# Batch loop of all five engine programs (SP, Pool, Act, DVE, PE) written out in Python instead of as run-time loops, with the PSUM claim bookkeeping adjusted

A Trainium2 kernel in raw Bass, reviewed for correctness before it was run.

## The reference

~~~python
import numpy as np
import jax
import jax.numpy as jnp
def _softmax(x, axis=-1):
    return jax.nn.softmax(x, axis=axis)
def _gelu(x):
    return jax.nn.gelu(x, approximate=True)
def _silu(x):
    return jax.nn.silu(x)
def _sigmoid(x):
    return jax.nn.sigmoid(x)
def _layernorm(x, axis=-1, eps=1e-05):
    m = jnp.mean(x, axis=axis, keepdims=True)
    v = jnp.var(x, axis=axis, keepdims=True)
    return (x - m) / jnp.sqrt(v + eps)
def _scatter_add(tgt, idx, src, axis=0):
    return tgt.at[idx].add(src)
def _segment_sum(src, seg, n):
    return jax.ops.segment_sum(src, seg, n)
kernel_name = 'mk_xattn_ffn_d2_seqx_r4_38396b'
def setup_inputs(seed: int=0):
    np.random.seed(seed)
    _w = jnp.asarray
    def _rec_inputs():
        import jax
        import jax.numpy as jnp
        _rk = jax.random.key(seed)
        x = -0.0002928 + 1 * jax.random.normal(jax.random.fold_in(_rk, 1), (64, 128, 256), jnp.float32)
        _lenS = 128 - jax.random.randint(jax.random.fold_in(_rk, 7), (64,), 0, max(1, 128 // 4) + 1, jnp.int32)
        _lenS2 = 128 - jax.random.randint(jax.random.fold_in(_rk, 8), (64,), 0, max(1, 128 // 4) + 1, jnp.int32)
        _ctx_1024P = jax.random.normal(jax.random.fold_in(_rk, 11), (64, 16, 256), jnp.float32)
        _ctx_1024c = jax.random.dirichlet(jax.random.fold_in(_rk, 511), 0.3 * jnp.ones((16,), jnp.float32), (64, 128))
        _ctx_1024t = jnp.einsum('bsk,bkd->bsd', _ctx_1024c, _ctx_1024P)
        _ctx_1024t = _ctx_1024t * jax.lax.rsqrt(jnp.mean(jnp.square(_ctx_1024t)) + 1e-12) * 0.953939
        ctx_1024 = -1.39393e-06 + 0.999914 * (_ctx_1024t + 0.3 * jax.random.normal(jax.random.fold_in(_rk, 611), (64, 128, 256), jnp.float32))
        _validS = jnp.arange(128)[None, :] < _lenS[:, None]
        _validS2 = jnp.arange(128)[None, :] < _lenS2[:, None]
        _causal = jnp.tril(jnp.ones((128, 128), dtype=bool))
        mask_Bx1xSxS2_if1 = jnp.where(jnp.ones((64, 1, 128, 128), dtype=bool), 1, 0).astype(jnp.int32)
        return (x, ctx_1024, _lenS2, mask_Bx1xSxS2_if1)
    x, ctx_1024, _lenS2, mask_Bx1xSxS2_if1 = _rec_inputs()
    def _L0_xattn_setup():
        import jax, jax.numpy as jnp
        import numpy as np
        D_MODEL = 256
        H = 16
        D_K = D_MODEL // H
        NEG_INF = -1000000000.0
        key = jax.random.key(seed)
        ks = jax.random.split(key, 12)
        B, S = (2, 512)
        scale = 1.0 / np.sqrt(D_MODEL)
        inp = {'q': jax.random.normal(ks[0], (B, S, D_MODEL), dtype=jnp.float32), 'k': jax.random.normal(ks[1], (B, S, D_MODEL), dtype=jnp.float32), 'v': jax.random.normal(ks[2], (B, S, D_MODEL), dtype=jnp.float32), 'mask': jnp.ones((B, 1, S, S), dtype=jnp.int32), 'w_q': jax.random.normal(ks[3], (D_MODEL, D_MODEL), dtype=jnp.float32) * scale, 'b_q': jnp.zeros((D_MODEL,), dtype=jnp.float32), 'w_k': jax.random.normal(ks[4], (D_MODEL, D_MODEL), dtype=jnp.float32) * scale, 'b_k': jnp.zeros((D_MODEL,), dtype=jnp.float32), 'w_v': jax.random.normal(ks[5], (D_MODEL, D_MODEL), dtype=jnp.float32) * scale, 'b_v': jnp.zeros((D_MODEL,), dtype=jnp.float32), 'w_o': jax.random.normal(ks[6], (D_MODEL, D_MODEL), dtype=jnp.float32) * scale, 'b_o': jnp.zeros((D_MODEL,), dtype=jnp.float32)}
        return inp
    _L0_xattn_all = _L0_xattn_setup()
    _L0_xattn_in = {k: v for k, v in _L0_xattn_all.items() if k in ('w_q', 'b_q', 'w_k', 'b_k', 'w_v', 'b_v', 'w_o', 'b_o')}
    del _L0_xattn_all
    def _L0_ffn_setup():
        import jax, jax.numpy as jnp
        import numpy as np
        EPS = 1e-05
        def _quantize(W):
            gamma = jnp.mean(jnp.abs(W))
            return jnp.clip(jnp.round(W / (gamma + EPS)), -1.0, 1.0)
        key = jax.random.key(seed)
        k_x, k_w1, k_b1, k_w2, k_b2 = jax.random.split(key, 5)
        n_embd = 256
        d_ff = 4 * n_embd
        B, S = (4, 1024)
        bound1 = 1.0 / np.sqrt(n_embd)
        bound2 = 1.0 / np.sqrt(d_ff)
        x = jax.random.normal(k_x, (B, S, n_embd), dtype=jnp.float32)
        W1 = jax.random.uniform(k_w1, (d_ff, n_embd), jnp.float32, -bound1, bound1)
        b1 = jax.random.uniform(k_b1, (d_ff,), jnp.float32, -bound1, bound1)
        W2 = jax.random.uniform(k_w2, (n_embd, d_ff), jnp.float32, -bound2, bound2)
        b2 = jax.random.uniform(k_b2, (n_embd,), jnp.float32, -bound2, bound2)
        return {'x': x, 'W1': W1, 'b1': b1, 'W2': W2, 'b2': b2}
    _L0_ffn_all = _L0_ffn_setup()
    _L0_ffn_in = {k: v for k, v in _L0_ffn_all.items() if k in ('W1', 'b1', 'W2', 'b2')}
    del _L0_ffn_all
    def _L1_xattn_setup():
        import jax, jax.numpy as jnp
        import numpy as np
        import math
        NEG = -1000000.0
        key = jax.random.key(seed)
        ks = jax.random.split(key, 8)
        B, S, D = (4, 512, 256)
        std = 1.0 / math.sqrt(D)
        return {'queries': jax.random.normal(ks[0], (B, S, D), jnp.float32), 'keys': jax.random.normal(ks[1], (B, S, D), jnp.float32), 'values': jax.random.normal(ks[2], (B, S, D), jnp.float32), 'valid_len': jax.random.randint(ks[3], (B,), 1, S, dtype=jnp.int64 if jax.config.jax_enable_x64 else jnp.int32), 'W_q': jax.random.normal(ks[4], (D, D), jnp.float32) * std, 'W_k': jax.random.normal(ks[5], (D, D), jnp.float32) * std, 'W_v': jax.random.normal(ks[6], (D, D), jnp.float32) * std, 'W_o': jax.random.normal(ks[7], (D, D), jnp.float32) * std}
    _L1_xattn_all = _L1_xattn_setup()
    _L1_xattn_in = {k: v for k, v in _L1_xattn_all.items() if k in ('W_q', 'W_k', 'W_v', 'W_o')}
    del _L1_xattn_all
    def _L1_ffn_setup():
        import jax, jax.numpy as jnp
        import numpy as np
        E = 8
        D = 256
        DO = 256
        R = 64
        H = 64
        B, T = (8, 512)
        key = jax.random.key(seed)
        ks = jax.random.split(key, 12)
        s = lambda k, shape, fan: jax.random.normal(k, shape, jnp.float32) / np.sqrt(fan)
        return {'x': jax.random.normal(ks[0], (B, T, D), jnp.float32), 'W_base': s(ks[1], (D, DO), D), 'b_base': jnp.zeros((DO,), jnp.float32), 'Wd1': s(ks[2], (E, D, H), D), 'bd1': jnp.zeros((E, H), jnp.float32), 'Wd2': s(ks[3], (E, H, D), H), 'bd2': jnp.zeros((E, D), jnp.float32), 'Wa_down': s(ks[4], (E, D, R), D), 'ba_down': jnp.zeros((E, R), jnp.float32), 'Wa_up': s(ks[5], (E, R, DO), R), 'ba_up': jnp.zeros((E, DO), jnp.float32)}
    _L1_ffn_all = _L1_ffn_setup()
    _L1_ffn_in = {k: v for k, v in _L1_ffn_all.items() if k in ('W_base', 'b_base', 'Wd1', 'bd1', 'Wd2', 'bd2', 'Wa_down', 'ba_down', 'Wa_up', 'ba_up')}
    del _L1_ffn_all
    return {'x': x, 'ctx_1024': ctx_1024, '_lenS2': _lenS2, 'mask_Bx1xSxS2_if1': mask_Bx1xSxS2_if1, 'L0_xattn_w_q': _L0_xattn_in['w_q'], 'L0_xattn_b_q': _L0_xattn_in['b_q'], 'L0_xattn_w_k': _L0_xattn_in['w_k'], 'L0_xattn_b_k': _L0_xattn_in['b_k'], 'L0_xattn_w_v': _L0_xattn_in['w_v'], 'L0_xattn_b_v': _L0_xattn_in['b_v'], 'L0_xattn_w_o': _L0_xattn_in['w_o'], 'L0_xattn_b_o': _L0_xattn_in['b_o'], 'L0_ffn_W1': _L0_ffn_in['W1'], 'L0_ffn_b1': _L0_ffn_in['b1'], 'L0_ffn_W2': _L0_ffn_in['W2'], 'L0_ffn_b2': _L0_ffn_in['b2'], 'L1_xattn_W_q': _L1_xattn_in['W_q'], 'L1_xattn_W_k': _L1_xattn_in['W_k'], 'L1_xattn_W_v': _L1_xattn_in['W_v'], 'L1_xattn_W_o': _L1_xattn_in['W_o'], 'L1_ffn_W_base': _L1_ffn_in['W_base'], 'L1_ffn_b_base': _L1_ffn_in['b_base'], 'L1_ffn_Wd1': _L1_ffn_in['Wd1'], 'L1_ffn_bd1': _L1_ffn_in['bd1'], 'L1_ffn_Wd2': _L1_ffn_in['Wd2'], 'L1_ffn_bd2': _L1_ffn_in['bd2'], 'L1_ffn_Wa_down': _L1_ffn_in['Wa_down'], 'L1_ffn_ba_down': _L1_ffn_in['ba_down'], 'L1_ffn_Wa_up': _L1_ffn_in['Wa_up'], 'L1_ffn_ba_up': _L1_ffn_in['ba_up']}
def reference(x, ctx_1024, _lenS2, mask_Bx1xSxS2_if1, L0_xattn_w_q, L0_xattn_b_q, L0_xattn_w_k, L0_xattn_b_k, L0_xattn_w_v, L0_xattn_b_v, L0_xattn_w_o, L0_xattn_b_o, L0_ffn_W1, L0_ffn_b1, L0_ffn_W2, L0_ffn_b2, L1_xattn_W_q, L1_xattn_W_k, L1_xattn_W_v, L1_xattn_W_o, L1_ffn_W_base, L1_ffn_b_base, L1_ffn_Wd1, L1_ffn_bd1, L1_ffn_Wd2, L1_ffn_bd2, L1_ffn_Wa_down, L1_ffn_ba_down, L1_ffn_Wa_up, L1_ffn_ba_up):
    import jax
    import jax.numpy as jnp
    def _L0_xattn_ref(q, k, v, mask, w_q, b_q, w_k, b_k, w_v, b_v, w_o, b_o):
        import jax, jax.numpy as jnp
        import numpy as np
        D_MODEL = 256
        H = 16
        D_K = D_MODEL // H
        NEG_INF = -1000000000.0
        B, S, _ = q.shape
        query = q @ w_q + b_q
        key_p = k @ w_k + b_k
        value = v @ w_v + b_v
        def split(x):
            return x.reshape(B, S, H, D_K).transpose(0, 2, 1, 3)
        query, key_p, value = (split(query), split(key_p), split(value))
        scores = jnp.einsum('bhqd,bhkd->bhqk', query, key_p) / jnp.sqrt(jnp.asarray(D_K, dtype=query.dtype))
        scores = jnp.where(mask == 0, NEG_INF, scores)
        attn = jax.nn.softmax(scores, axis=-1)
        out = jnp.einsum('bhqk,bhkd->bhqd', attn, value)
        out = out.transpose(0, 2, 1, 3).reshape(B, S, H * D_K)
        return out @ w_o + b_o
    def _L0_ffn_ref(x, W1, b1, W2, b2):
        import jax, jax.numpy as jnp
        import numpy as np
        EPS = 1e-05
        def _quantize(W):
            gamma = jnp.mean(jnp.abs(W))
            return jnp.clip(jnp.round(W / (gamma + EPS)), -1.0, 1.0)
        Wq1 = _quantize(W1)
        Wq2 = _quantize(W2)
        h = jax.nn.relu(jnp.einsum('bsd,fd->bsf', x, Wq1) + b1)
        out = jnp.einsum('bsf,df->bsd', h, Wq2) + b2
        return out
    def _L1_xattn_ref(queries, keys, values, valid_len, W_q, W_k, W_v, W_o):
        import jax, jax.numpy as jnp
        import numpy as np
        import math
        NEG = -1000000.0
        NUM_HEADS = 16
        B, S, D = queries.shape
        hd = D // NUM_HEADS
        def split_heads(x):
            return x.reshape(B, -1, NUM_HEADS, hd).transpose(0, 2, 1, 3)
        q = split_heads(queries @ W_q.T)
        k = split_heads(keys @ W_k.T)
        v = split_heads(values @ W_v.T)
        scale = 1.0 / math.sqrt(hd)
        scores = jnp.einsum('bhqd,bhkd->bhqk', q, k) * scale
        kpos = jnp.arange(scores.shape[-1])
        pad_mask = kpos[None, None, None, :] >= valid_len[:, None, None, None]
        scores = jnp.where(pad_mask, NEG, scores)
        attn = jax.nn.softmax(scores, axis=-1)
        out = jnp.einsum('bhqk,bhkd->bhqd', attn, v)
        out = out.transpose(0, 2, 1, 3).reshape(B, -1, D)
        return out @ W_o.T
    def _L1_ffn_ref(x, W_base, b_base, Wd1, bd1, Wd2, bd2, Wa_down, ba_down, Wa_up, ba_up):
        import jax, jax.numpy as jnp
        import numpy as np
        E = 8
        D = 256
        DO = 256
        R = 64
        H = 64
        B, T = (8, 512)
        base = jnp.einsum('btd,do->bto', x, W_base) + b_base
        h = jax.nn.relu(jnp.einsum('btd,edh->ebth', x, Wd1) + bd1[:, None, None, :])
        recon = jnp.einsum('ebth,ehd->ebtd', h, Wd2) + bd2[:, None, None, :]
        losses = jnp.mean((recon - x[None]) ** 2, axis=(2, 3))
        idx = jnp.argmin(losses, axis=0)
        a = jax.nn.relu(jnp.einsum('btd,bdr->btr', x, Wa_down[idx]) + ba_down[idx][:, None, :])
        adapter_out = jnp.einsum('btr,bro->bto', a, Wa_up[idx]) + ba_up[idx][:, None, :]
        return base + adapter_out
    x = x + _L0_xattn_ref(_layernorm(x, axis=-1), ctx_1024, ctx_1024, mask_Bx1xSxS2_if1, L0_xattn_w_q, L0_xattn_b_q, L0_xattn_w_k, L0_xattn_b_k, L0_xattn_w_v, L0_xattn_b_v, L0_xattn_w_o, L0_xattn_b_o)
    x = x + _L0_ffn_ref(_layernorm(x, axis=-1), L0_ffn_W1, L0_ffn_b1, L0_ffn_W2, L0_ffn_b2)
    x = x + _L1_xattn_ref(_layernorm(x, axis=-1), ctx_1024, ctx_1024, _lenS2, L1_xattn_W_q, L1_xattn_W_k, L1_xattn_W_v, L1_xattn_W_o)
    x = x + _L1_ffn_ref(_layernorm(x, axis=-1), L1_ffn_W_base, L1_ffn_b_base, L1_ffn_Wd1, L1_ffn_bd1, L1_ffn_Wd2, L1_ffn_bd2, L1_ffn_Wa_down, L1_ffn_ba_down, L1_ffn_Wa_up, L1_ffn_ba_up)
    return x
_drawn_inputs = setup_inputs
def setup_inputs(seed=0):
    import zlib
    import numpy as np
    out = dict(_drawn_inputs(seed))
    spreads = {'L0_xattn_b_q': (0.0, 0.423),
     'L0_xattn_b_k': (0.0, 2.0),
     'L0_xattn_b_v': (0.0, 0.1),
     'L0_xattn_b_o': (0.0, 0.1),
     'L1_ffn_b_base': (0.0, 2.0),
     'L1_ffn_bd1': (0.0, 0.8),
     'L1_ffn_bd2': (0.0, 0.8),
     'L1_ffn_ba_down': (0.0, 2.0),
     'L1_ffn_ba_up': (0.0, 2.0)}
    factors = {'L0_ffn_b1': 8.0,
     'L0_ffn_b2': 183.411,
     'L1_xattn_W_q': 8.0,
     'L1_xattn_W_k': 8.0,
     'L1_xattn_W_v': 8.0,
     'L1_xattn_W_o': 8.0,
     'L1_ffn_W_base': 8.0,
     'L1_ffn_Wd1': 8.0,
     'L1_ffn_Wd2': 8.0,
     'L1_ffn_Wa_down': 8.0,
     'L1_ffn_Wa_up': 8.0}
    for name, (base, spread) in spreads.items():
        noise = np.random.default_rng([zlib.crc32(name.encode()), seed]).standard_normal(out[name].shape)
        drawn = base * np.exp(spread * noise) if base else spread * noise
        out[name] = jnp.asarray(drawn.astype(out[name].dtype))
    for name, factor in factors.items():
        out[name] = (out[name] * factor).astype(out[name].dtype)
    return out
~~~

## The kernel before

This version passed the check below.

Parts that the change does not touch are left out, as marked.

~~~python
from contextlib import ExitStack
import numpy as np
import concourse.bass as bass
from concourse import mybir
F32 = mybir.dt.float32
F16 = mybir.dt.float16
BF16 = mybir.dt.bfloat16
I32 = mybir.dt.int32
U32 = mybir.dt.uint32
ALU = mybir.AluOpType
ACT = mybir.ActivationFunctionType
AX = mybir.AxisListType
RADD = bass.bass_isa.ReduceOp.add
P = 128
B = 64
D = 256
KD = D // P
H = 16
HD = D // H
F = 1024
KF = F // P
E = 8
R = 64
CB = 4
NC = 2
IB = CB * NC
ITERS = B // IB
CT = CB * P
AW = KD * R + D + 1
UNITS = 2 * IB
UH = H // 2
PAIRS = H // 2
EARLY_K = (10, 14)
LAG = 3
EPS = 1e-5
HUGE = 3e38
ROUND = 1.5 * 2.0 ** 23
SCALE = 0.25
FILL = (-4e9, -4e6)
# ... lines 40 to 59 left out
def build(nc, x, ctx_in, lens, mask, wq0, bq0, wk0, bk0, wv0, bv0, wo0, bo0, w1t, b1, w2t, b2,
          wq1, wk1, wv1, wo1, w_base, wd1, bd1, wd2, bd2, adapters, out):
    with ExitStack() as ctx:
        def sb(name, shape, dt):
            return ctx.enter_context(nc.sbuf_tensor(name, shape, dt))
        def pb(name, shape):
            return ctx.enter_context(nc.psum_tensor(name, shape, F32))
        def sem(name):
            return ctx.enter_context(nc.semaphore(name))
# ... lines 69 to 132 left out
        S = [pb(f"psS{k}", [P, 1024]) for k in range(2)]
        T = [pb(f"psT{k}", [P, 512]) for k in range(2)]
        V = pb("psV", [P, 512])
        O = pb("psO", [P, 512])
# ... lines 137 to 189 left out
        STACK_K = 16 * 2 * 4 * 4
        STACK = STACK_K + 16 * 4 * 4
        GATHER = 16 * CB
# ... lines 193 to 212 left out
        WEIGHTS = [(ctx_w[:], rows(src)) for ctx_w, src in (
# ... lines 214 to 218 left out
                    (bd1s[:], bd1.rearrange("(m e) r -> (e r) m", e=2)),
                    (lens_i[:], lens.rearrange("(a n) -> a n", a=1).to_broadcast([P, B]))]
        WEIGHTS += [(wd1s[:, k], wd1[:, P * k:P * k + P, :].rearrange("e p r -> p e r")) for k in range(KD)]
        WEIGHTS += [(bd2s[:, :, k], bd2[:, P * k:P * k + P].rearrange("e p -> p e")) for k in range(KD)]
        WEIGHTS += [(wd2s[R * s:R * s + R, s:E:2, :], wd2[s:E:2].rearrange("e r d -> r e d")) for s in range(2)]
        N_W = len(WEIGHTS)
        N_ZEROS = 3
        block = ctx.enter_context(nc.Block())
        @block.sync
        def _(sp):
            n_ffn = 0
            for dst, src in ((w1_ld.rearrange("p (k f) -> p k f", k=KD), w1t.rearrange("(k p) f -> p k f", p=P)),
                             (w2_ld.rearrange("p (k d) -> p k d", k=KF), w2t.rearrange("(k p) d -> p k d", p=P))):
                sp.dma_start(dst, src).then_inc(ffn_w_loaded, 16)
                n_ffn += 1
            sp.wait_ge(zeros_set, N_ZEROS)
            with nc.allow_non_contiguous_dma(reason="biases, one or a few for each partition, once"):
                for dst, src in WEIGHTS:
                    sp.dma_start(dst, src).then_inc(w_loaded, 16)
            def load(b0):
                sp.dma_start(ctx_ld, cv[:, bass.ds(b0, IB), :]).then_inc(ctx_loaded, 16)
                sp.dma_start(x_ld, xv[:, bass.ds(b0, IB), :]).then_inc(x_loaded, 16)
                sp.dma_start(mask_ld, mv_dram[:, bass.ds(b0, IB), :]).then_inc(mask_loaded, 16)
            def stack(it, l, c, j):
                scores_ready.done(sp, it, UNITS * (l - 1) + 8 * c + 7)
                if j == 0:
                    if l:
                        ffn_ready.done(sp, it, 0)
                    else:
                        recon_ready.past(sp, it, NC * E - 1)
                qk_high.done(sp, it, part_index(l, c, j, KD - 1))
                qk_low.done(sp, it, part_index(l, c, j, KD - 1))
                for quad in range(4):
                    part = quad // 2 if j == 0 else quad % 2
                    src = packed[:, c, j, part].rearrange("p k t -> p (k t)")
                    for r in range(4):
                        if j == 0:
                            sp.dma_start(qst[32 * quad:32 * quad + 32, c, r].rearrange("p k t -> p (k t)"),
                                         src[32 * r:32 * r + 32]).then_inc(stacked[c], 16)
                        else:
                            for s in range(2):
                                row = 32 * quad + HD * s
                                sp.dma_start(kst[row:row + HD, c, r, s].rearrange("p k t -> p (k t)"),
                                             src[32 * r + HD * s:32 * r + HD * s + HD])\
                                    .then_inc(stacked[c], 16)
            load(0)
            stack(-1, 2, 0, 1)
            with sp.Fori(0, ITERS) as it:
                stack(it, 0, 0, 0)
                stack(it, 0, 1, 1)
                stack(it, 0, 1, 0)
                for c in range(NC):
                    stack(it, 1, c, 1)
                for c in range(NC):
                    stack(it, 1, c, 0)
                mixed_ready.done(sp, it, 2 * IB - 1)
                load((it + 1) % ITERS * IB)
                oproj_ready.done(sp, it, 2 * IB - 1)
                up_ready.past(sp, it, NC - 1)
                for c in range(NC):
                    for b in range(CB):
                        expert_found.done(sp, it, c * CB + b)
                        carry(sp, sp_tally)
                        e = sp.value_load(lidx[0:1, c * CB + b, 0:1], min_val=0, max_val=E - 1)
                        sp.dma_start(adapter[c][b], adapters[bass.ds(e, 1)].rearrange("a p n -> p (a n)"))\
                            .then_inc(gathered[c], 16)
                stack(it, 2, 0, 1)
            sp.wait_ge(stacked[0], ITERS * 2 * STACK + (STACK_K + 16))
            for loaded in (ctx_loaded, x_loaded, mask_loaded):
                sp.wait_ge(loaded, 16 * (ITERS + 1))
            sp.wait_ge(stored[0], 16 * (ITERS + 1))
            sp.wait_ge(stored[1], 16 * (ITERS + 1))
        @block.gpsimd
        def _(pool):
            for s in (veps_ready, rstd_ready, bias_added, shifted):
                s.prime(pool)
            nc.gpsimd.memset(ident[:], 0.0).then_inc(consts_set, 1)
            nc.gpsimd.memset(sel[:], 0.0).then_inc(consts_set, 1)
            nc.gpsimd.memset(ones[:], 1.0).then_inc(consts_ready, 1)
            nc.gpsimd.memset(mhalf[:], -0.5).then_inc(consts_ready, 1)
            nc.gpsimd.iota(kpos[:], pattern=[[1, P]], base=0, channel_multiplier=0,
                           allow_small_or_imprecise_dtypes=True).then_inc(consts_ready, 1)
            pool.wait_ge(consts_set, 2)
            nc.gpsimd.affine_select(out=ident[:], in_=ident[:], compare_op=ALU.not_equal, fill=1.0,
                                    base=0, pattern=[[-1, P]], channel_multiplier=1).then_inc(consts_ready, 1)
            nc.gpsimd.memset(sel[:, 0, 0:HD], 1.0).then_inc(consts_ready, 1)
            nc.gpsimd.memset(sel[:, 1, HD:2 * HD], 1.0).then_inc(consts_ready, 1)
            for w in range(2):
                pool.wait_ge(gamma_part, w + 1)
                nc.gpsimd.partition_all_reduce(gam[:, 2 + w:3 + w], gam[:, w:w + 1], P, RADD).then_inc(gamma_sum, 1)
            pool.wait_ge(w_loaded, 16 * N_W)
            pool.wait_ge(consts_ready, 7)
            def rstd_of(it, s, c):
                moments.done(pool, it, (s * NC + c) * CB + CB - 1)
                if s:
                    normed.done(pool, it, ((s - 1) * NC + c) * CB + CB - 1)
                else:
                    normed.past(pool, it, (3 * NC + c) * CB + CB - 1)
                b0 = c * CB
                carry(pool, pool_tally)
                nc.gpsimd.tensor_scalar(veps[:, b0:b0 + CB], mv[:, b0:b0 + CB, 1], EPS, None, ALU.add)\
                    .then_inc(veps_ready.sem, 1)
                veps_ready.done(pool, it, s * NC + c)
                nc.gpsimd.tensor_tensor(rstd[:, b0:b0 + CB], veps[:, b0:b0 + CB], mhalf[:, 0:CB], ALU.pow)\
                    .then_inc(rstd_ready.sem, 1)
            for c in range(NC):
                rstd_of(-1, 4, c)
            with pool.Fori(0, ITERS) as it:
                pool.wait_ge(x_loaded, it * 16 + 16)
                for c in range(NC):
                    pool.wait_ge(stored[c], it * 16 + 16)
                    nc.gpsimd.tensor_tensor(xr[:, c * CB:c * CB + CB, :], x_ld[:, c * CB:c * CB + CB, :],
                                            bob[:].unsqueeze(1).to_broadcast([P, CB, D]), ALU.add)\
                        .then_inc(bias_added.sem, 1)
                for l in range(2):
                    for u in range(UNITS):
                        g = UNITS * l + u
                        max_done.done(pool, it, g)
                        nc.gpsimd.tensor_tensor(sm[:, g % 4], sm[:, g % 4],
                                                mx[:, g % 4].unsqueeze(2).to_broadcast([P, UH, P]),
                                                ALU.subtract).then_inc(shifted.sem, 1)
                    for c in range(NC):
                        rstd_of(it, 2 * l + 1, c)
                    if l == 0:
                        for c in range(NC):
                            normed.done(pool, it, (NC + c) * CB + CB - 1)
                            blk = xr[:, c * CB:c * CB + CB, :]
                            nc.gpsimd.tensor_tensor(blk, blk, b2b[:].unsqueeze(1).to_broadcast([P, CB, D]),
                                                    ALU.add).then_inc(bias_added.sem, 1)
                        for c in range(NC):
                            rstd_of(it, 2, c)
                for c in range(NC):
                    rstd_of(it, 4, c)
        @block.scalar
        def _(act):
            for s in (ctxT_copied, xT_copied, qk_high, exp_done, probsT_copied, mixed_copied, h_relu, hd_relu,
                      squared, a_relu):
                s.prime(act)
            for c in range(NC):
                act.sem_inc(stored[c], 16)
                act.sem_inc(stacked[c], 16)
            act.wait_ge(w_loaded, 16 * N_W)
            def store(it, c):
                y_ready.done(act, it, c)
                act.dma_start(outv[:, bass.ds(it * IB + c * CB, CB), :],
                              xr[:, c * CB:c * CB + CB, :]).then_inc(stored[c], 16)
            def copy_xT(it, s, c):
                xT_ready.done(act, it, s * NC + c)
                if s == 0:
                    up_ready.past(act, it, c)
                elif s == 1:
                    q_ready.done(act, it, c)
                elif s == 2:
                    h_ready.done(act, it, 4 * c + 3)
                else:
# ... lines 374 to 378 left out
                    nc.scalar.activation(xT[c][:].rearrange("p k t -> p (k t)"), S[0][:], ACT.Copy)\
                        .then_inc(xT_copied.sem, 1)
            def high_parts(it, l, c, j):
                (k_ready if j else q_ready).done(act, it, 2 * l + c)
                if j:
                    act.wait_ge(stacked[c], (it * 2 + l) * STACK + 16)
                elif l:
                    ffn_ready.done(act, it, 1)
                src = S[0] if j else S[1]
                for m in range(KD):
                    nc.scalar.activation(packed[:, c, j, 0, m], src[:, m * CT:m * CT + CT], ACT.Identity,
                                         bias=bqk[:, l % 2, j, m:m + 1]).then_inc(qk_high.sem, 1)
            def attention(it, l):
                for t in range(UNITS + 2 + LAG):
                    if l == 0 and t in EARLY_K:
                        high_parts(it, 1, EARLY_K.index(t), 1)
                    if t >= 6 and t % 2 == 0 and (t - 6) // 2 < IB:
                        g = l * IB + (t - 6) // 2
                        mixed_ready.done(act, it, g)
                        oproj_ready.slot(act, it, g, 2)
                        nc.scalar.activation(mixed[:, g % 2], V[:], ACT.Copy).then_inc(mixed_copied.sem, 1)
                    if 2 <= t < UNITS + 2:
                        g = UNITS * l + t - 2
                        shifted.done(act, it, g)
                        nc.scalar.activation(sm[:, g % 4], sm[:, g % 4], ACT.Exp, scale=SCALE)\
                            .then_inc(exp_done.sem, 1)
                    if LAG <= t < UNITS + LAG:
                        u = t - LAG
                        g = UNITS * l + u
                        if g >= 2:
                            mixed_ready.done(act, it, g // 2 - 1)
                        else:
                            mixed_ready.past(act, it, 2 * IB - 1)
                            bound_ready.done(act, it, 0)
                        for q in range(2):
                            probsT_ready.done(act, it, 2 * g + q)
                            nc.scalar.activation(pT[:, u % 2, 4 * q:4 * q + 4].rearrange("p h t -> p (h t)"),
                                                 T[q][:], ACT.Copy).then_inc(probsT_copied.sem, 1)
            def next_keys(it):
                for c in range(NC):
                    ctxT_ready.done(act, it, NC + c)
                    v_ready.done(act, it, 2 * NC - 1)
                    nc.scalar.activation(ctxT[:, c].rearrange("p k t -> p (k t)"), S[c][:], ACT.Copy)\
                        .then_inc(ctxT_copied.sem, 1)
                for c in range(NC):
                    high_parts(it, 2, c, 1)
            next_keys(-1)
            with act.Fori(0, ITERS) as it:
                for l in range(2):
                    for c in range(NC):
                        copy_xT(it, 2 * l, c)
                        high_parts(it, l, c, 0)
                    attention(it, l)
                    if l == 0:
                        for c in range(NC):
                            copy_xT(it, 1, c)
                            for m in range(KF):
                                if m % 2 == 0:
                                    h_ready.done(act, it, (KF * c + m) // 2)
                                    if KF * c + m >= 4:
                                        h_low.done(act, it, (KF * c + m) // 2 - 2)
                                    else:
                                        squared.past(act, it, squared.per - 1)
                                nc.scalar.activation(work[:, m // 2 % 2, m % 2],
                                                     S[(m // 2 + 1) % 2][:, (m % 2) * CT:(m % 2) * CT + CT],
                                                     ACT.Relu, bias=b1s[:, m:m + 1]).then_inc(h_relu.sem, 1)
                for c in range(NC):
                    copy_xT(it, 3, c)
                    scores_ready.done(act, it, 2 * UNITS - 1)
                    for m in range(E // 2):
                        if m % 2 == 0:
                            hd_ready.done(act, it, 2 * c + m // 2)
                        nc.scalar.activation(hd[c][:, m], S[(m // 2 + 1) % 2][:, (m % 2) * CT:(m % 2) * CT + CT],
                                             ACT.Relu, bias=bd1s[:, m:m + 1]).then_inc(hd_relu.sem, 1)
                    if c == 0:
                        loss_ready.past(act, it, NC - 1)
                    for e in range(E):
                        diffed.done(act, it, (E * c + e) * KD + 1)
                        for b in range(CB):
                            blk = work[:, e % 2, :, P * b:P * b + P]
                            k = (c * CB + b) * E + e
                            nc.scalar.activation(blk, blk, ACT.Square, accum_out=acc[:, k:k + 1])\
                                .then_inc(squared.sem, 1)
                next_keys(it)
                for c in range(NC):
                    down_ready.done(act, it, c)
                    if c:
                        up_ready.done(act, it, c - 1)
                    else:
                        up_ready.past(act, it, NC - 1)
                    for b in range(CB):
                        nc.scalar.activation(aT[0:R, P * b:P * b + P], T[c][0:R, P * b:P * b + P], ACT.Relu,
                                             bias=adapter[c][b][0:R, AW - 1:AW]).then_inc(a_relu.sem, 1)
                for c in range(NC):
                    store(it, c)
        @block.vector
        def _(dve):
# ... lines 476 to 580 left out
                        mixed_copied.done(dve, it, g)
                        den = mixed[:, g % 2, 2 * P:4 * P]
                        nc.vector.reciprocal(den, den).then_inc(recip_done.sem, 1)
                        recip_done.done(dve, it, g)
                        nc.vector.tensor_tensor(attT[:, g % 2], attT[:, g % 2], den, ALU.mult)\
                            .then_inc(attT_ready.sem, 1)
                    if b2_ >= 0 and b2_ % 2 == 0 and b2_ // 2 < IB:
                        b = b2_ // 2
                        g = l * IB + b
                        oproj_ready.done(dve, it, g)
                        if l == 0:
                            bias_added.done(dve, it, b // CB)
                        nc.vector.tensor_tensor(xr[:, b], O[:, 0:D], xr[:, b], ALU.add).then_inc(att_added.sem, 1)
                    if b3_ >= 0 and b3_ % 2 == 0 and b3_ // 2 < IB:
                        statistics(it, 2 * l + 1, b3_ // 2)
                    if t - 11 >= 0 and t % 2 == 1 and (t - 11) // 2 < IB:
                        aggregate(it, 2 * l + 1, (t - 11) // 2)
                    if t == 19:
                        normalise(it, 2 * l + 1, 0)
                normalise(it, 2 * l + 1, 1)
            def bounds(it):
                scores_ready.past(dve, it, 2 * UNITS - 1)
                masked.past(dve, it, 2 * UNITS - 1)
                dve.wait_ge(mask_loaded, it * 16 + 16)
                nc.vector.tensor_scalar(bound[:, 0], mask_ld, 0.0, HUGE, ALU.not_equal, ALU.mult)\
                    .then_inc(bound_part.sem, 1)
                for b in range(IB):
                    ins = nc.vector.tensor_scalar(bound[:, 1, b], kpos[:], lens_f[:, bass.ds(it * IB + b, 1)], HUGE, ALU.is_lt,
                                                  ALU.mult)
                ins.then_inc(bound_part.sem, 1)
                bound_part.done(dve, it, 0)
                nc.vector.tensor_scalar(bound[:, 0], bound[:, 0], FILL[0], None, ALU.add)\
                    .then_inc(bound_ready.sem, 1)
                bound_part.done(dve, it, 1)
                nc.vector.tensor_scalar(bound[:, 1], bound[:, 1], FILL[1], None, ALU.add)\
                    .then_inc(bound_ready.sem, 1)
            def next_moments(it):
                for c in range(NC):
                    for b in range(CB):
                        statistics(it, 4, c * CB + b)
                    for b in range(CB):
                        aggregate(it, 4, c * CB + b)
            next_moments(-1)
            for c in range(NC):
                normalise(-1, 4, c)
            for c in range(NC):
                low_parts(-1, 2, c, 1)
            with dve.Fori(0, ITERS) as it:
                for l in range(2):
                    if l:
                        for c in range(NC):
                            normalise(it, 2, c)
                    for c in range(NC):
                        low_parts(it, l, c, 0)
                        values(it, l, c)
                    if l == 0:
                        bounds(it)
                    attention(it, l)
                    if l == 0:
                        for c in range(NC):
                            xT_copied.done(dve, it, NC + c)
                            nc.vector.tensor_tensor(xs16[c][:, 1].rearrange("p k t -> p (k t)"), S[0][:],
                                                    xs16[c][:, 0].rearrange("p k t -> p (k t)"),
                                                    ALU.subtract).then_inc(x_low.sem, 1)
                            if c == 0:
                                scores_ready.done(dve, it, UNITS - 1)
                            else:
                                for k in range(NC):
                                    dve.wait_ge(stacked[k], (it * 2 + 1) * STACK + (STACK_K + 16))
                            for j in range(KF // 2):
                                h_relu.done(dve, it, KF * c + 2 * j + 1)
                                nc.vector.tensor_copy(hh[c][:, 2 * j:2 * j + 2], work[:, j % 2])\
                                    .then_inc(h_high.sem, 1)
                                h_high.done(dve, it, 4 * c + j)
                                nc.vector.tensor_tensor(hl[c][:, 2 * j:2 * j + 2], work[:, j % 2],
                                                        hh[c][:, 2 * j:2 * j + 2], ALU.subtract)\
                                    .then_inc(h_low.sem, 1)
                        for c in range(NC):
                            ffn_ready.done(dve, it, c)
                            bias_added.done(dve, it, NC + c)
                            blk = xr[:, c * CB:c * CB + CB].rearrange("p b d -> p (b d)")
                            nc.vector.tensor_tensor(blk, S[1][:], blk, ALU.add).then_inc(ffn_added.sem, 1)
                            for b in range(CB):
                                statistics(it, 2, c * CB + b)
                            for b in range(CB):
                                aggregate(it, 2, c * CB + b)
                def choose(c):
                    loss_ready.done(dve, it, c)
                    k = c * CB * E
                    best_loss.past(dve, it, NC * CB - 1)
                    nc.vector.tensor_scalar(lneg[:, k:k + CB * E], V[0:1, 0:CB * E], -1.0, None, ALU.mult)\
                        .then_inc(loss_out.sem, 1)
                    loss_out.done(dve, it, c)
                    carry(dve, dve_tally)
                    for b in range(CB):
# ... lines 676 to 711 left out
        def _(pe):
            for s in (ctxT_ready, xT_ready, q_ready, k_ready, v_ready, scores_ready, probsT_ready,
                      mixed_ready, oproj_ready, h_ready, ffn_ready, hd_ready, recon_ready, loss_ready,
                      down_ready, up_ready):
                s.prime(pe)
            pe.wait_ge(w_loaded, 16 * N_W)
            pe.wait_ge(consts_ready, 7)
            pe.wait_ge(quant, 13)
            reader = {"S0": (y_ready, 0), "S1": (y_ready, 1), "T0": (a_relu, CB - 1), "T1": (a_relu, 2 * CB - 1),
                      "V": (loss_out, 1), "O": (att_added, 2 * IB - 1)}
            first = dict(reader)
            seen = set()
            def claim(it, tile, signal_, n):
                sig, m = reader[tile]
                if tile in seen:
                    sig.done(pe, it, m)
                else:
                    sig.past(pe, it, m)
                seen.add(tile)
                reader[tile] = (signal_, n)
            def flip(it, dst, src, last):
# ... lines 733 to 737 left out
            def transpose_x(it, s, c):
                claim(it, "S0", *((x_low, c) if s == 1 else (xT_copied, s * NC + c)))
                normed.done(pe, it, s * IB + c * CB + CB - 1)
                flip(it, S[0], xn[c], xT_ready)
            def project(dst, w, src, last):
# ... lines 743 to 750 left out
            def next_keys(it):
                pe.wait_ge(ctx_loaded, it * 16 + 32)
                for c in range(NC):
                    claim(it, f"S{c}", ctxT_copied, NC + c)
                    flip(it, S[c], ctx_ld[:, c * CB:c * CB + CB], ctxT_ready)
                for c in range(NC):
                    ctxT_copied.done(pe, it, NC + c)
                    project_k(it, 2, c)
            def attention(it, l):
                def scores(u):
# ... lines 761 to 763 left out
                    if u % 8 == 0:
                        pe.wait_ge(stacked[c], (it * 2 + l + 1) * STACK + 16)
                    t0 = (b % CB) * P
                    for a in range(4):
# ... lines 768 to 771 left out
                def transposes(u):
                    g = UNITS * l + u
                    exp_done.done(pe, it, g)
                    for q in range(2):
                        claim(it, f"T{q}", probsT_copied, 2 * g + q)
                        for h in range(4):
                            ins = nc.tensor.transpose(T[q][:, h * P:h * P + P], sm[:, g % 4, 4 * q + h], ident[:])
                        ins.then_inc(probsT_ready.sem, 1)
                def mix(u):
                    g = UNITS * l + u
                    b, half = u // 2, u % 2
                    c = b // CB
                    if half == 0:
                        claim(it, "V", mixed_copied, l * IB + b)
                        v_copied.done(pe, it, l * IB + b)
                    probsT_copied.done(pe, it, 2 * g + 1)
                    for part in range(2):
                        for s in range(2):
                            for a in range(4):
                                pair = 4 * half + a
                                w = v2[:, c, b % CB, pair, 2 * s:2 * s + 2] if part == 0 else sel[:, s]
                                if part == 0:
                                    w = w.rearrange("p s d -> p (s d)")
                                ins = nc.tensor.matmul(
                                    V[32 * a:32 * a + 32, (2 * part + half) * P:(2 * part + half) * P + P], w,
                                    pT[:, half, 2 * a + s], start=(s == 0), stop=(s == 1))
                    if half:
                        ins.then_inc(mixed_ready.sem, 1)
                def output(b):
                    g = l * IB + b
                    claim(it, "O", att_added, g)
                    attT_ready.done(pe, it, g)
                    for k in range(KD):
                        ins = nc.tensor.matmul(O[:, 0:D], attT[:, g % 2, k * P:k * P + P], wo[l][:, k],
                                               start=(k == 0), stop=(k == KD - 1))
                    ins.then_inc(oproj_ready.sem, 1)
                for t in range(UNITS + LAG + 5):
                    if l == 0 and t in EARLY_K:
                        project_k(it, 1, EARLY_K.index(t))
                    if t < UNITS:
                        scores(t)
                    if LAG <= t < UNITS + LAG:
                        transposes(t - LAG)
                    if LAG + 1 <= t < UNITS + LAG + 1:
                        mix(t - LAG - 1)
                    if t >= 8 and t % 2 == 0 and (t - 8) // 2 < IB:
                        output((t - 8) // 2)
            next_keys(-1)
            qk_low.done(pe, -1, part_index(2, NC - 1, 1, KD - 1))
            ctxT_copied.done(pe, -1, 2 * NC - 1)
            reader.update(first)
            seen.clear()
            with pe.Fori(0, ITERS) as it:
                for l in range(2):
                    for c in range(NC):
                        transpose_x(it, 2 * l, c)
                        claim(it, "S1", qk_low, part_index(l, c, 0, KD - 1))
                        xT_copied.done(pe, it, 2 * l * NC + c)
                        project(S[1], wq[l], xT[c], q_ready)
                        if l == 0:
                            ctxT_copied.done(pe, it, c)
                        claim(it, "S1", v_copied, l * IB + c * CB + CB - 1)
                        for b in range(CB):
                            for k in range(KD):
                                ins = nc.tensor.matmul(S[1][:, b * D:b * D + D], ctxT[:, c, k, b * P:b * P + P],
                                                       wv[l][:, k], start=(k == 0), stop=(k == KD - 1))
                        ins.then_inc(v_ready.sem, 1)
                    attention(it, l)
                    if l == 0:
                        for c in range(NC):
                            transpose_x(it, 1, c)
                            x_low.done(pe, it, c)
                            for j in range(KF // 2):
                                claim(it, f"S{(j + 1) % 2}", h_relu, KF * c + 2 * j + 1)
                                for m in range(2):
                                    f0 = (2 * j + m) * P
                                    for n in range(2 * KD):
                                        k, part = n // 2, n % 2
                                        ins = nc.tensor.matmul(S[(j + 1) % 2][:, m * CT:m * CT + CT],
                                                               w1q[:, k, f0:f0 + P], xs16[c][:, part, k],
                                                               start=(n == 0), stop=(n == 2 * KD - 1))
                                ins.then_inc(h_ready.sem, 1)
                        for c in range(NC):
                            claim(it, "S1", ffn_added, c)
                            h_low.done(pe, it, 4 * c + 3)
                            for b in range(CB):
                                for n in range(2 * KF):
                                    k, part = n // 2, (hh, hl)[n % 2][c]
                                    ins = nc.tensor.matmul(S[1][:, b * D:b * D + D], part[:, k, b * P:b * P + P],
                                                           w2q[:, k], start=(n == 0), stop=(n == 2 * KF - 1))
                            ins.then_inc(ffn_ready.sem, 1)
                for c in range(NC):
                    transpose_x(it, 3, c)
                    xT_copied.done(pe, it, 3 * NC + c)
                    for j in range(2):
                        claim(it, f"S{(j + 1) % 2}", hd_relu, 4 * c + 2 * j + 1)
                        for m in range(2):
                            e0 = 2 * (2 * j + m)
                            for k in range(KD):
                                ins = nc.tensor.matmul(S[(j + 1) % 2][:, m * CT:m * CT + CT],
# ... lines 872 to 874 left out
                    for e in range(E):
                        claim(it, f"S{(e + 1) % 2}", diffed, (E * c + e) * KD + 1)
                        hd_relu.done(pe, it, 4 * c + e // 2)
                        for m in range(KD):
                            ins = nc.tensor.matmul(S[(e + 1) % 2][:, m * CT:m * CT + CT],
# ... lines 880 to 882 left out
                    claim(it, "V", loss_out, c)
                    squared.done(pe, it, CB * E * (c + 1) - 1)
                    nc.tensor.matmul(V[0:1, 0:CB * E], ones[:], acc[:, CB * E * c:CB * E * c + CB * E],
                                     start=True, stop=True).then_inc(loss_ready.sem, 1)
                next_keys(it)
                for c in range(NC):
                    pe.wait_ge(gathered[c], it * GATHER + GATHER)
                    claim(it, f"T{c}", a_relu, c * CB + CB - 1)
                    for b in range(CB):
# ... lines 892 to 896 left out
                    for b in range(CB):
                        for k in range(KD):
                            nc.tensor.matmul(S[c][:, b * D:b * D + D], xT[c][:, k, b * P:b * P + P], wb[:, k],
                                             start=(k == 0), stop=False)
                        a_relu.done(pe, it, c * CB + b)
                        ins = nc.tensor.matmul(S[c][:, b * D:b * D + D], aT[:, b * P:b * P + P], adapter[c][b][0:R + 2, KD * R:KD * R + D],
                                               start=False, stop=True)
                    ins.then_inc(up_ready.sem, 1)
            assert reader == first, reader
_ARGS = [
# ... lines 907 to 914 left out
_TRANSPOSED = {"w1t", "w2t", "wq1", "wk1", "wv1", "wo1"}
# ... lines 916 to 924 left out
def kernel(**inputs):
    import concourse.bacc as bacc
    from concourse.bass_utils import run_bass_kernel_spmd
    nc = bacc.Bacc("TRN2", target_bir_lowering=False, num_devices=1)
    arrays, args = {}, []
    for name, key in _ARGS:
# ... lines 931 to 933 left out
        args.append(nc.dram_tensor(f"in_{name}", a.shape, mybir.dt.from_np(a.dtype), kind="ExternalInput").ap())
# ... lines 935 to 937 left out
    args.append(nc.dram_tensor("in_adapters", a.shape, F32, kind="ExternalInput").ap())
    y = nc.dram_tensor("out_y", (B, P, D), F32, kind="ExternalOutput").ap()
# ... lines 940 to 944 left out
~~~

## The change

The kernel handles 64 sequences in eight trips of eight. Each engine program ran those trips as its own hardware loop, with `it` held in a register. This version lets Python write the eight trips out, so wait thresholds, DRAM offsets and the `lens_f` column become constants and the loop branches and register arithmetic disappear. The PE program's record of which PSUM tiles were claimed in the current trip is emptied at the top of every trip, so each tile's first claim still refers to the previous trip.

~~~diff
--- before.py
+++ after.py
@@ -262,9 +262,9 @@
                                              src[32 * r + HD * s:32 * r + HD * s + HD])\
                                     .then_inc(stacked[c], 16)
             load(0)
             stack(-1, 2, 0, 1)
-            with sp.Fori(0, ITERS) as it:
+            for it in range(ITERS):
                 stack(it, 0, 0, 0)
                 stack(it, 0, 1, 1)
                 stack(it, 0, 1, 0)
                 for c in range(NC):
@@ -322,9 +322,9 @@
                 nc.gpsimd.tensor_tensor(rstd[:, b0:b0 + CB], veps[:, b0:b0 + CB], mhalf[:, 0:CB], ALU.pow)\
                     .then_inc(rstd_ready.sem, 1)
             for c in range(NC):
                 rstd_of(-1, 4, c)
-            with pool.Fori(0, ITERS) as it:
+            for it in range(ITERS):
                 pool.wait_ge(x_loaded, it * 16 + 16)
                 for c in range(NC):
                     pool.wait_ge(stored[c], it * 16 + 16)
                     nc.gpsimd.tensor_tensor(xr[:, c * CB:c * CB + CB, :], x_ld[:, c * CB:c * CB + CB, :],
@@ -422,9 +422,9 @@
                         .then_inc(ctxT_copied.sem, 1)
                 for c in range(NC):
                     high_parts(it, 2, c, 1)
             next_keys(-1)
-            with act.Fori(0, ITERS) as it:
+            for it in range(ITERS):
                 for l in range(2):
                     for c in range(NC):
                         copy_xT(it, 2 * l, c)
                         high_parts(it, l, c, 0)
@@ -624,9 +624,9 @@
             for c in range(NC):
                 normalise(-1, 4, c)
             for c in range(NC):
                 low_parts(-1, 2, c, 1)
-            with dve.Fori(0, ITERS) as it:
+            for it in range(ITERS):
                 for l in range(2):
                     if l:
                         for c in range(NC):
                             normalise(it, 2, c)
@@ -819,10 +819,10 @@
             next_keys(-1)
             qk_low.done(pe, -1, part_index(2, NC - 1, 1, KD - 1))
             ctxT_copied.done(pe, -1, 2 * NC - 1)
             reader.update(first)
-            seen.clear()
-            with pe.Fori(0, ITERS) as it:
+            for it in range(ITERS):
+                seen.clear()
                 for l in range(2):
                     for c in range(NC):
                         transpose_x(it, 2 * l, c)
                         claim(it, "S1", qk_low, part_index(l, c, 0, KD - 1))
~~~

## The check

The check is the build for the chip, then a run in the instruction-level simulator with its race detector on. The run must end, and the outputs must be finite and agree with the reference within bounds. The ways it can end:

A. it passes
B. a data race: two accesses to the same memory (SBUF, PSUM or DRAM) that nothing orders, a PSUM bank conflict among them
C. a semaphore race: a wait that different increments can meet, or an increment or clear that is not ordered with a wait and can change what the wait sees
D. deadlock or hang: instructions wait on each other for ever, whether the build finds the cycle, the simulator stops, or the run times out
E. NaN or inf turns up in an output or on the way
F. wrong values: finite, but they differ from the reference by more than the check allows
G. a read of memory that was never written or still holds another tile's data, or an access out of bounds
H. the build refuses the kernel: no space, an operand or instruction that the hardware rules do not allow, or a check of the builder such as low-precision accumulation
I. the chip stops the program with an error

## The review, before the run

**Python state that used to be traced once.** This is the main danger of unrolling.
- `claim` uses `sig.done(pe, it, m)` if the tile is in `seen`, otherwise `sig.past(pe, it, m)`. Had `seen` not been emptied per trip, trip 1 would wait for this trip's `y_ready` before writing S0, which is a deadlock.
- `seen.clear()` is now the first statement of every trip.
- `reader` must also equal `first` at each trip's start. `reader.update(first)` does this for trip 0. The body ended in `first` before (`assert reader == first, reader`), so every later trip starts there too.
- The last claims agree: S0/S1 reset by `y_ready`, T by `a_relu`, V by `loss_out` 1, O by `att_added` 2*IB-1.

**Integer trip numbers in the helpers.** The prologues already call `next_keys(-1)`, `rstd_of(-1, 4, c)`, `normalise(-1, 4, c)`, `low_parts(-1, 2, c, 1)` and `stack(-1, 2, 0, 1)`. So `done` and the shared helpers accept plain integers. `past` on trip 0 asks for no more than `prime` gives, as when the register held 0.

**`stacked` counts.**
- A K stack is 32 DMAs, 512 counts. A Q stack is 16 DMAs, 256 counts. `STACK` is 768.
- Each `c` gets two of each per trip, 1536 counts.
- For c=0: 16 from Act, 512 from the prologue, 8 * 1536 = 12288. The total of 12816 equals SP's closing wait.
- For c=1 the total is 12304, exactly PE's last threshold (7*2+1+1)*768+16.
- 12816 was already an immediate before the change, so the new constants are no larger.

**Loads.** There are nine, load(0) plus eight. The last is `(7 + 1) % 8 * 8 = 0`, as before. `ctx_loaded` at `it * 16 + 32` needs 144 at trip 7, which is 9 * 16. The refill waits for `mixed_ready.done(sp, it, 2 * IB - 1)`, downstream of the readers of the data that it overwrites in `ctx_ld`, `x_ld` and `mask_ld`.

**Stores.** Act seeds 16 and adds 16 per trip. Pool waits for `it * 16 + 16` before rewriting `xr`, so the previous store has read it. The final wait of 144 matches. The output slices are disjoint.

**Same-engine order.** A loop branch is no completion fence, so removing it removes no ordering that the body was entitled to. The needed waits are explicit: `veps_ready.done`, `recip_done.done`, `bound_part.done`, `h_high.done`. Constant waits in front of matmuls, activations and DMAs already occur in the prologues.

**Shapes and operands.** `bass.ds` with an integer was used by `load(0)`. The store's and `lens_f`'s slices keep their shape and become static. No PSUM tile, matmul flag or dtype changes, so `start` and bank use within a trip stay the same. Numerics are identical.

**Closures.** `choose(c)` reads `it` from the enclosing function, is redefined each trip, and so sees the current value.

**Least trusted place.** `e = sp.value_load(lidx[...], ...)` now appears 64 times in straight-line code instead of 8. If its registers were never reused, SP could run out. Each `e` is dead after its one DMA, and the kernel is built through `bacc.Bacc`, which allocates registers. The old loop bodies on Act and PE needed far more distinct `it`-based expressions than a register file could hold without reuse, and the new code needs fewer live values.

`carry(...)` takes no trip argument and its body is not shown. A plain increment, or a Python-side count, behaves properly under unrolling: 64 calls on SP and 66 on Pool. Hidden trip state in the omitted DVE lines would be the other surprise, but the old code reset nothing before `dve.Fori`.

**Size.** The programs grow roughly eightfold, to tens of thousands of instructions. Executed work is the same minus branches, so only build time rises.

Chances: A 84%, B 3%, C 2%, D 3%, E 0.5%, F 1.5%, G 1%, H 4.5%, I 0.5%.

Forecast: A.

## The result

The version passed the check. It also gave the right result on a Trainium2 chip.

## An earlier try

An earlier version of this change deadlocked:

~~~text
DeadlockException: Deadlock detected!
simulate(): machine quiescent with 19 timeline(s) still parked — deadlock:
  core 0 I-16034: parked on SemWait { wait: SyncWait { sync_type: semaphore, id: 146, ant_name: Some("y_ready"), wait_mode: sem_ge_imm, wait_value: Some(5), wait_reg: None }, receive_overhead_ns: 12 }
  core 0 I-3107: parked on SemWait { wait: SyncWait { sync_type: semaphore, id: 134, ant_name: Some("max_done"), wait_mode: sem_ge_imm, wait_value: Some(65), wait_reg: None }, receive_overhead_ns: 35 }
  core 0 I-3109: parked on DeviceAcquire { device: Engine { engine: Pool, component: WAIT_STAGE }, role: OTHER, parts: DeviceParts { mask: 65535, mode: 0 } }
  core 0 I-3111: parked on DeviceAcquire { device: Engine { engine: Pool, component: WAIT_STAGE }, role: OTHER, parts: DeviceParts { mask: 65535, mode: 0 } }
  core 0 I-3113: parked on DeviceAcquire { device: Engine { engine: Pool, component: WAIT_STAGE }, role: OTHER, parts: DeviceParts { mask: 65535, mode: 0 } }
  core 0 I-3115: parked on DeviceAcquire { device: Engine { engine: Pool, component: WAIT_STAGE }, role: OTHER, parts: DeviceParts { mask: 65535, mode: 0 } }
[cut]
~~~

From that version to this one:

~~~diff
--- before.py
+++ after.py
@@ -814,20 +814,20 @@
                         transposes(t - LAG)
                     if LAG + 1 <= t < UNITS + LAG + 1:
                         mix(t - LAG - 1)
                     if t >= 8 and t % 2 == 0 and (t - 8) // 2 < IB:
                         output((t - 8) // 2)
             next_keys(-1)
             qk_low.done(pe, -1, part_index(2, NC - 1, 1, KD - 1))
             ctxT_copied.done(pe, -1, 2 * NC - 1)
             reader.update(first)
-            seen.clear()
             for it in range(ITERS):
+                seen.clear()
                 for l in range(2):
                     for c in range(NC):
                         transpose_x(it, 2 * l, c)
                         claim(it, "S1", qk_low, part_index(l, c, 0, KD - 1))
                         xT_copied.done(pe, it, 2 * l * NC + c)
                         project(S[1], wq[l], xT[c], q_ready)
                         if l == 0:
                             ctxT_copied.done(pe, it, c)
                         claim(it, "S1", v_copied, l * IB + c * CB + CB - 1)
~~~

## Which parts matter

Each of these was run through the same check:

- the change without its part at lines 266 to 266 (from `with sp.Fori(0, ITERS) as it:`) of the kernel before: passed the check
- the change without its part at lines 326 to 326 (from `with pool.Fori(0, ITERS) as it:`) of the kernel before: passed the check
- the change without its part at lines 426 to 426 (from `with act.Fori(0, ITERS) as it:`) of the kernel before: passed the check

## Why

**Python state across trips is the only place known to break.** The PE function's `claim` chooses the kind of wait while Python traces it: `if tile in seen:` gives `sig.done(pe, it, m)`, otherwise `sig.past(pe, it, m)`. Under `pe.Fori` the body was traced once, so `seen.clear()` before the loop was enough. With `for it in range(ITERS):` the body is traced eight times, and `seen` fills during trip 0. The passing version empties it as the first statement of each trip.

**The earlier try decides this point.** It differs only in that `seen.clear()` stood before the loop, and it deadlocked.
- At the top of trip 1 the PE program calls `transpose_x(it, 0, 0)`, whose first act is a claim of `"S0"`.
- At that point `reader["S0"]` is `(y_ready, 0)`. With `"S0"` already in `seen`, the claim becomes `y_ready.done(pe, 1, 0)`.
- The report shows a wait on `y_ready` for 5. The helper's code is left out, but 5 fits (1+1)*2+0+1: two per trip, with one trip's worth primed. Under the same reading, `past` would ask for 3, and 4 are there after trip 0.

**Waiter and holder in code order.** The waiter is the first claim of trip 1 on PE. `y_ready` marks the read of the result that PE's `up_ready` matmuls leave in `S[c]`, and those matmuls are the last work of the same trip on PE. So PE waits at the top of a trip for something that follows its own last work in that trip.

The Act program's `store` for trip 1, `c` = 0, would ask for the same count. It stands after `copy_xT(it, 0, 0)`, which needs PE's transpose first, so Act cannot have reached it.

Pool's `max_done` wait for 65 is a consequence. (1+1)*32+0+1 = 65 is the first unit of trip 1, and its scores come from PE's `attention`, after the blocked claim.

**The record of last readers.** `reader` equals `first` at each trip's start. `reader.update(first)` does it for trip 0. The claim sequence does not depend on `it`, and the version before passed its `assert reader == first, reader` after one traced body, so every later trip starts there too.

**Integer trip numbers.** Putting `Fori` back on SP, on Pool or on Act, one at a time, passes. On those three engines register and integer trip numbers therefore both work beside the four other engines unrolled. The prologues, such as `next_keys(-1)`, already passed integers. DVE alone and PE alone as hardware loops are not among the runs shown.

**Counts.** `stacked[0]` reaches 16 + 512 + 8*1536 = 12816, which is SP's closing wait `ITERS * 2 * STACK + (STACK_K + 16)`. Loads and stores reach 144. Unrolling changes none of these totals.

**Not settled.** The build accepted `sp.value_load` written out 64 times, but nothing printed shows how its registers are reused. The state behind `carry` is in left-out lines. No timing is shown, so whether the unrolled version is faster is unknown.

## On a chip

A simulator pass does not show how the longer straight-line programs are fetched on silicon: the Trainium skill's "Advanced Engine Details and Errata" page describes a small instruction cache with 256-instruction lines, which bears on speed. As to correctness, this version also gave the right result on a Trainium2 chip. No time for either version is shown.

## The review in hindsight

The review was right, and its first section was the deciding step. It treated `seen` and `reader` as Python state that used to be traced once, and found `seen.clear()` at the head of each trip. It said that without this "trip 1 would wait for this trip's `y_ready` before writing S0, which is a deadlock". The earlier try parked on exactly that semaphore, at the count that belongs to trip 1.

Its least trusted place, 64 `sp.value_load` calls, was a fair doubt, and the build closed it.

One statement went further than its support. "so only build time rises" speaks about run time, which nothing shown measures; the size of the instruction cache is a reason for caution. "A loop branch is no completion fence" was stated without a source, but the Trainium skill supports it: its page "VectorE: DVE Perf Modes" counts a loop's branch among the instructions that the sequencer handles alone, and its page "PSUM — Partial Sum Buffer" says that the sequencer waits only until earlier instructions are dispatched, not until they complete. What `Fori` emits besides the branch is not shown.

## What to carry to other kernels

When a run-time loop becomes a Python loop, list every Python object that the body changes while it is traced, and ask what it holds at the start of the second trip. A set that decides between "this trip" and "previous trip" must be reset inside the loop; left outside, it made PE's first wait of trip 1 ask for work from the end of trip 1. A record that one trip returns to its starting value needs no reset, but confirm that with an assertion such as `assert reader == first, reader` at the end of each trip; placed after the loop, as here, it looks at the last trip alone.
